# Vision-transformer layer with windowed attention and a routed expert FFN

A Trainium2 kernel in raw Bass, and a series of changes to it. Each change is traced through the code, then its result is given.

Setup blocks split the weights into high and low fp16 parts, and `nc.Fori(0, STEPS)` then runs 32 trips over pairs of images. In a trip, projections come first, and a loop of `PIPE` steps then pipelines 64 attention units. TensorE makes scores, transposes and value products in PSUM banks. VectorE finds row minima and low parts, ScalarE does exponentials and high parts, and GpSimd divides. SP stacks queries and keys by DMA, and counted semaphores order the use of buffers, slots and banks.

## The inputs

The reference program's inputs, by name, type and shape:

~~~text
x: float32 [64, 3, 224, 224]
cls_tok: float32 [1, 1, 192]
L0_tok_W_proj: float32 [192, 768]
L0_tok_b_proj: float32 [192]
L0_attn_wq: float32 [4, 192, 192]
L0_attn_wk: float32 [4, 192, 192]
L0_attn_wv: float32 [4, 192, 192]
L0_attn_wo: float32 [4, 192, 192]
L0_attn_w_gate: float32 [192, 768]
L0_attn_w_up: float32 [192, 768]
L0_ffn_gate_w: float32 [192, 4]
L0_ffn_gate_b: float32 [4]
L0_ffn_gate_center: float32 [4]
L0_ffn_w1: float32 [4, 192, 768]
L0_ffn_b1: float32 [4, 768]
L0_ffn_w2: float32 [4, 768, 192]
L0_ffn_b2: float32 [4, 192]
~~~

## The kernel

This version passes the check below. Parts that the changes do not touch are left out, as marked.

~~~python
from contextlib import ExitStack
import concourse.bass as bass
from concourse import mybir
F32 = mybir.dt.float32
F16 = mybir.dt.float16
ALU = mybir.AluOpType
ACT = mybir.ActivationFunctionType
AX_X = mybir.AxisListType.X
IMGS = 64
PAIR = 2
STEPS = IMGS // PAIR
TOK = 197
TP = PAIR * TOK
D = 192
KB = 96
DB = D // KB
PATCH = 768
PKT = PATCH // 128
E = 4
HD = 16
G = E * D // KB
HG = KB // HD
HU = HG // 2
HP = HG // 2
KS, QS = 3, 2
VW = 2 * HD + 1
WIN = 64
HID = 768
HM = HID // 128
ROWS = (128, TOK - 128)
QW = (0, 128)
KW0 = (0, TOK - 2 * 69)
KWN = (128, 138)
UNITS = G * 8
WSCALE = 256.0
INV = 1.0 / WSCALE
DVE_SHIFTS = ()
MASKED = 61440.0
MASK_ID = 16384.0
LN_EPS = 1e-5
def tile_of(tt):
    half, img = tt // 2, tt % 2
    return half, img, TOK * img + 128 * half, ROWS[half]
def unit_of(u):
    return u // 8, u // 4 % 2, u // 2 % 2, u % 2
def twos_of(g):
    return [(0, 3, 3 * (g // 3), g % 3)] if g < 6 else [(0, 2, 6, g - 6), (2, 1, g, 2)]
def vit_layer(nc, x_t, wp, tok_bias, wqkv, wo, wgu, gate_w, gate_bc, w1, b1, w2, b2, ident, mask_id,
              masks, out):
    with ExitStack() as ctx:
        def sb(name, shape, dt=F32):
            return ctx.enter_context(nc.sbuf_tensor(name, shape, dt))
        def sem(name):
            return ctx.enter_context(nc.semaphore(name))
# ... lines 55 to 76 left out
        veps = sb("veps", [128, 4])
        rstd = sb("rstd", [128, 4])
        power = sb("power", [128, 4])
        qt_f, kt_f = sb("qt_f", [128, 2 * G * TP], F16), sb("kt_f", [128, 2 * G * TP], F16)
        stacks_f = sb("stacks_f", [128, (KS * HG + QS * HP) * TP], F16)
        v_f = sb("v_f", [128, PAIR * 3 * E * 12 * VW], F16)
        qt = qt_f[0:KB].rearrange("p (g s t) -> p g s t", s=2, g=G)
        kt = kt_f[0:KB].rearrange("p (g s t) -> p g s t", s=2, g=G)
        ot = qt_f[:].rearrange("p (e c t) -> p e c t", e=E, c=4)
        kst = stacks_f[:, 0:KS * HG * TP].rearrange("p (b h t) -> p b h t", b=KS, h=HG)
        qst = stacks_f[:, KS * HG * TP:].rearrange("p (b h t) -> p b h t", b=QS, h=HP)
        v = v_f[:].rearrange("p (i n h c) -> p i n h c", i=PAIR, n=3, h=E * 12)
        XR, PR = 3, 4
        p_s = sb("p_s", [128, XR * HU * KWN[1]])
        sig = p_s[:, 0:4 * D].rearrange("p (t d) -> p t d", t=4)
        smin = sb("smin", [128, XR, HU])
        pt_f = sb("pt_f", [128, PR * 2 * HU * KWN[1]], F16)
        pt = pt_f[:].rearrange("p (r s n) -> p r s n", r=PR, s=2)
        gated = pt_f[:, 0:8 * D].bitcast(F32).rearrange("p (t d) -> p t d", t=4)
        o_raw = sb("o_raw", [128, 2, PAIR, HG, VW])
        o_rcp = sb("o_rcp", [128, 2, PAIR, HG, 1])
        o_e = sb("o_e", [128, 2, 4, 256])
# ... lines 99 to 103 left out
        GR = 3
# ... lines 105 to 109 left out
        bank = [ctx.enter_context(nc.psum_tensor(f"bank{n}", [128, 512], F32)) for n in range(8)]
# ... lines 111 to 122 left out
        S = {n: sem(n) for n in names}
# ... lines 124 to 132 left out
        def flat(t, part, rows):
            a = t[0:rows, part]
            n = len(a.shape)
            return a if n == 2 else a.rearrange({3: "p a b -> p (a b)", 4: "p a b c -> p (a b c)"}[n])
# ... lines 137 to 148 left out
        D_PASSES = ((0, 0, 0), (0, 0, 1), (1, 0, 0), (0, 1, 2), (1, 1, 2))
        def product(psum, passes):
            for n, (stat, mov) in enumerate(passes):
                mm = nc.tensor.matmul(psum, stat, mov, start=(n == 0), stop=(n == len(passes) - 1))
            return mm
        PATCH_BANK, PATCH_PARTS = 7, 3
        def patch_psum(tt):
            return bank[PATCH_BANK][0:tile_of(tt)[3], D * (tt % 2):D * (tt % 2) + D]
        def patch_part(pe, n):
# ... lines 158 to 166 left out
            if part == PATCH_PARTS - 1:
                mm.then_inc(S["patch_mm"], 1)
        def turn(pe, z, ready, b0, done):
            for tt in range(4):
                _, _, c0, rows = tile_of(tt)
                if ready:
                    pe.wait_ge(S[ready], tt + 1)
                for blk in range(2):
                    mm = nc.tensor.transpose(bank[b0 + blk][:, c0:c0 + rows],
                                             z[0:rows, tt, 128 * blk:128 * blk + 128], ident_s[0:rows, 0:rows])
            mm.then_inc(S[done], 1)
        def high_of(act, b0, target, done, his):
            act.wait_ge(S[done], 1)
            for blk in range(2):
                nc.scalar.copy(target[:, 2 * blk, :], bank[b0 + blk][:, 0:TP]).then_inc(S[his], 1)
        def low_of(dve, b0, target, his, los):
            dve.wait_ge(S[his], 1)
            nc.vector.tensor_tensor(target[:, 1, :], bank[b0][:, 0:TP], target[:, 0, :],
                                    ALU.subtract).then_inc(S[los], 1)
            dve.wait_ge(S[his], 2)
            nc.vector.tensor_tensor(target[64:128, 2, :], bank[b0 + 1][64:128, 0:TP], target[64:128, 2, :],
                                    ALU.subtract).then_inc(S[los], 1)
        class Chain:
            def __init__(self, dve):
                self.dve, self.n = dve, 0
# ... lines 192 to 195 left out
        def moments(chain, src, tt):
            half, img, _, rows = tile_of(tt)
            chain(nc.vector.bn_stats(stats[0:rows, tt, :], src[0:rows, tt, :]))
            chain(nc.vector.bn_aggr(mv[0:rows, tt, :], stats[0:rows, tt, :]))
            if img == 1:
                nc.vector.tensor_scalar(veps[0:rows, 2 * half:2 * half + 2], mv[0:rows, tt - 1:tt + 1, 1],
                                        LN_EPS, None, ALU.add).then_inc(S["var_ready"], 1)
        def inverse_std(pool, times):
            for half in range(2):
                t0, rows = 2 * half, ROWS[half]
                pool.wait_ge(S["var_ready"], 2 * times + half + 1)
                nc.gpsimd.tensor_tensor(rstd[0:rows, t0:t0 + 2], veps[0:rows, t0:t0 + 2],
                                        power[0:rows, t0:t0 + 2], ALU.pow).then_inc(S["rstd_ready"], 1)
        def normalise(dve, times, src, z, ready, tt):
            half, _, _, rows = tile_of(tt)
            dve.wait_ge(S["rstd_ready"], 2 * times + half + 1)
            for z0, z_n, s0 in ((0, D, 0), (D, 64, 128)):
                ins = nc.vector.tensor_scalar(z[0:rows, tt, z0:z0 + z_n], src[0:rows, tt, s0:s0 + z_n],
                                              mv[0:rows, tt, 0:1], rstd[0:rows, tt:tt + 1], ALU.subtract,
                                              ALU.mult)
            ins.then_inc(S[ready], 1)
# ... lines 217 to 255 left out
        def copy_onehot(dve):
            dve.wait_ge(S["oht_mm"], 1)
            nc.vector.tensor_copy(oht[:], bank[7][0:E, 0:TP]).then_inc(S["oht_ready"], 1)
        def bias2(pe):
            pe.wait_ge(S["oht_ready"], 1)
# ... lines 261 to 266 left out
        def add_bias2(dve):
            for half in range(2):
                rows, t0 = ROWS[half], 2 * half
                dve.wait_ge(S["b2_mm"], half + 1)
                nc.vector.tensor_tensor(acc[0:rows, t0:t0 + 2, :], h[0:rows, t0:t0 + 2, :],
                                        bank[6 + half][0:rows, 0:2 * D].rearrange("p (t d) -> p t d", t=2),
                                        ALU.add).then_inc(S["acc_ready"], 1)
        HID_BANK, OUT_BANK, EARLY = 6, 4, 2
# ... lines 275 to 302 left out
        def gelu(act, a):
# ... lines 304 to 307 left out
            nc.scalar.activation(gel[:, a % GR, :], bank[HID_BANK + a % 2][:, 0:TP], ACT.Gelu,
                                 bias=b1_s[:, e, m:m + 1], scale=INV).then_inc(S["gel_ready"], 1)
        def hidden_high(eng, copy, a):
            e, m = divmod(a, HM)
            if m == 0 and e >= 1:
                eng.wait_ge(S["ffn_mm"], 4 * e)
            eng.wait_ge(S["gel_ready"], a + 1)
            copy(ht[:, 0, m, :], gel[:, a % GR, :]).then_inc(S["ht_hi"], 1)
        def experts_act(act):
            for a in range(HM * E):
                gelu(act, a)
                if a < HM:
                    hidden_high(act, nc.scalar.copy, a)
        def low_on_dve(a):
            return a >= HM and a % 2 == 1
        def wait_low(eng, a):
            done = S["ht_lo_dve" if low_on_dve(a) else "ht_lo"]
            eng.wait_ge(done, sum(low_on_dve(n) == low_on_dve(a) for n in range(a + 1)))
        def hidden_low(eng, tensor_tensor, a):
            eng.wait_ge(S["ht_hi"], a + 1)
            tensor_tensor(ht[:, 1, a % HM, :], gel[:, a % GR, :], ht[:, 0, a % HM, :], ALU.subtract
                          ).then_inc(S["ht_lo_dve" if low_on_dve(a) else "ht_lo"], 1)
        def experts_pool(pool, e):
            for a in range(HM * e, HM * e + HM):
                if not low_on_dve(a):
                    hidden_low(pool, nc.gpsimd.tensor_tensor, a)
# ... lines 334 to 341 left out
        def add_expert(dve, b):
# ... lines 343 to 346 left out
            nc.vector.scalar_tensor_tensor(out=acc[0:rows, tt, :], in0=bank[OUT_BANK + b % 2][0:rows, 0:D],
                                           scalar=onehot_inv[0:rows, tt, e:e + 1], in1=acc[0:rows, tt, :],
                                           op0=ALU.mult, op1=ALU.add).then_inc(S["acc_ready"], 1)
        def store(sp, pair):
            for tt in range(4):
                half, img, _, rows = tile_of(tt)
                sp.wait_ge(S["acc_ready"], 2 + 4 * (E - 1) + tt + 1)
                sp.dma_start(out[pair, img, 128 * half:128 * half + rows, :],
                             acc[0:rows, tt, :]).then_inc(y_out, 16)
        with nc.Block() as block:
            @block.sync
            def _(sp):
                sp.dma_start(x_raw, x_t[0]).then_inc(x_in, 16)
                consts = [(ident_s, ident), (mask_id_s, mask_id), (masks_s, masks),
                          (tok_bias_s, tok_bias), (b1_s, b1)]
                sp.dma_start(gate_bc_s[:], gate_bc).then_inc(y_out, 16)
                sp.dma_start(wo_raw, wo).then_inc(const_in, 16)
                sp.dma_start(wgu_raw, wgu).then_inc(const_in, 16)
                for n, (stage, c0, cols, rows, src, _, _, free) in enumerate(splits):
                    if free:
                        sp.wait_ge(split_lo, free)
                    sp.dma_start(stage[0:rows, c0:c0 + cols], src).then_inc(stage_in, 16)
                    sp.wait_ge(stage_in, 16 * (n + 1))
                for dst, src in consts:
                    sp.dma_start(dst[:], src).then_inc(const_in, 16)
                sp.wait_ge(const_in, 16 * (2 + len(consts)))
            @block.scalar
            def _(act):
                for n, (stage, c0, cols, rows, _, target, scale, _) in enumerate(splits):
                    act.wait_ge(stage_in, 16 * (n + 1))
                    nc.scalar.activation(target(0), stage[0:rows, c0:c0 + cols], ACT.Copy,
                                         scale=scale).then_inc(split_hi, 1)
                for g in range(2 * E):
                    act.wait_ge(merge_mm, g + 1)
                    nc.scalar.activation(wgu_s[:, 0, g, :], bank[g][:, 0:2 * D], ACT.Copy,
                                         scale=WSCALE).then_inc(split_hi, 1)
                act.wait_ge(x_in, 16)
                nc.scalar.copy(x_s[:, 0], x_raw).then_inc(split_hi, 1)
            @block.vector
            def _(dve):
                for n, (stage, c0, cols, rows, _, target, scale, _) in enumerate(splits):
                    dve.wait_ge(split_hi, n + 1)
                    nc.vector.scalar_tensor_tensor(out=target(1), in0=stage[0:rows, c0:c0 + cols],
                                                   scalar=scale, in1=target(0), op0=ALU.mult,
                                                   op1=ALU.subtract).then_inc(split_lo, 1)
                for g in range(2 * E):
                    dve.wait_ge(split_hi, len(splits) + g + 1)
                    nc.vector.scalar_tensor_tensor(out=wgu_s[:, 1, g, :], in0=bank[g][:, 0:2 * D],
                                                   scalar=WSCALE, in1=wgu_s[:, 0, g, :], op0=ALU.mult,
                                                   op1=ALU.subtract).then_inc(split_lo, 1)
                dve.wait_ge(split_hi, len(splits) + 2 * E + 1)
                nc.vector.tensor_tensor(x_s[:, 1], x_raw, x_s[:, 0], ALU.subtract).then_inc(split_lo, 1)
                dve.wait_ge(split_lo, 4)
                nc.vector.memset(v[:, :, :, :, 2 * HD:VW], 1.0)
                nc.vector.memset(power[:], -0.5)
                for e in range(E):
                    nc.vector.memset(rank_s[:, e:e + 1], float(E - e))
            @block.tensor
            def _(pe):
                pe.wait_ge(const_in, 16 * 2)
                for g in range(2 * E):
                    e, i0 = g // 2, g % 2 * 128
                    for k in range(DB):
                        mm = nc.tensor.matmul(bank[g][:, 0:2 * D], wo_raw[:, k, e, i0:i0 + 128],
                                              wgu_raw[:, e * DB + k, :], start=(k == 0), stop=(k == DB - 1))
                    mm.then_inc(merge_mm, 1)
        with nc.Block() as block:
            @block.sync
            def _(sp):
                sp.dma_start(x_raw, x_t[1]).then_inc(x_in, 16)
            @block.tensor
            def _(pe):
                for n in range(4 * PATCH_PARTS):
                    patch_part(pe, n)
                turn(pe, z, "z1_ready", 4, "z1t_mm")
            @block.scalar
            def _(act):
                high_of(act, 4, zt1, "z1t_mm", "z1t_hi")
            @block.gpsimd
            def _(pool):
                inverse_std(pool, 0)
            @block.vector
            def _(dve):
                nc.vector.memset(stacks_f[:], 0.0)
                chain = Chain(dve)
                for half in range(2):
                    dve.wait_ge(S["patch_mm"], 2 * half + 2)
                    add_token_bias(half).then_inc(S["embedded"], 1)
                    dve.wait_ge(S["embedded"], half + 1)
                    for img in range(PAIR):
                        moments(chain, h_next, 2 * half + img)
                for tt in range(4):
                    normalise(dve, 0, h_next, z, "z1_ready", tt)
                low_of(dve, 4, zt1, "z1t_hi", "z1t_lo")
                dve.wait_ge(S["z1t_mm"], 1)
                nc.vector.memset(z[:], 0.0)
                nc.vector.memset(h[:], 0.0)
# ... lines 444 to 448 left out
        def last_use(b):
            return max(n for n in range(len(proj)) if n % PB == b) + 1
# ... lines 451 to 455 left out
        def proj_target(n, part):
            kind, j = proj[n]
            if kind == "v":
                half, img, _, rows = tile_of(j // 2)
                return v[0:rows, img, 2 * half, 24 * (j % 2):24 * (j % 2) + 24, part * HD:part * HD + HD]
            return (kt if kind == "k" else qt)[:, j, part, :]
        def proj_src(n):
            p = proj_psum(n)
            return p.rearrange("p (h d) -> p h d", d=HD) if proj[n][0] == "v" else p
        def proj_scale(n):
            return -INV * HD ** -0.5 if proj[n][0] == "q" else INV
        def projected(g):
            return 2 * 3 if g < 3 else len(proj)
        def stacks_done(g):
            return sum(16 * 9 * len(twos_of(n)) for n in range(g % 3, g + 1, 3))
        def queries_left(e):
            return [g for g in range(2 * e + 2, G)
                    if any(j0 <= j < j0 + n for _, n, j0, _ in twos_of(g) for j in (2 * e, 2 * e + 1))]
        SR, TR = 3, 3
        T_BANK, O_BANK, OT_BANK = SR, SR + TR, 7
        GU_BANKS = [u % SR for u in range(UNITS - SR, UNITS)] + [T_BANK] * (SR == 3)
        def o_bank(rows):
            return bank[O_BANK][0:rows, 0:PAIR * HG * VW].rearrange("p (i h c) -> p i h c", i=PAIR, h=HG)
        def p_slot(u):
            c0 = u % XR * HU * KWN[1]
            return p_s[0:ROWS[unit_of(u)[1]], c0:c0 + HU * KWN[unit_of(u)[1]]]
        def split_heads(ap):
            return ap.rearrange("p (h k) -> p h k", h=HU)
        def shift_on_dve(u):
            return u % 4 in DVE_SHIFTS
        LAG_T, LAG_HI, LAG_LO, LAG_PV = 2, 3, 4, 5
        LAG_OC, LAG_OR = 6, 7
        OT_STEP, OT_GAP, OT_HI, OT_LO = 25, 3, 1, 2
        PATCH_STEP, PATCH_GAP, PATCH_LAG = 6, 2, 2
        GU_STEPS = {64: 0, 66: 1, 69: 2, 70: 3}
        LN_STEPS = (66, 68)
        PIPE = 16 * (E - 1) + OT_STEP + OT_GAP + OT_LO + 1
        def window_at(s, lag):
            u = s - lag
            return u // 4 if 0 <= u < UNITS and u % 4 == 3 else None
        def patch_at(s):
            n, half = s - PATCH_STEP, 2 * PATCH_PARTS
            if 0 <= n < half:
                return n
            return n - PATCH_GAP if half <= n - PATCH_GAP < 2 * half else None
        def turned_at(s):
            e, left = divmod(s - OT_STEP, 16)
            return (e, left // OT_GAP) if 0 <= e < E and left in (0, OT_GAP) else None
        with nc.Fori(0, STEPS) as i:
            with nc.Block(no_gpsimd_drain=True) as block:
                @block.sync
                def _(sp):
                    def stack_queries(g):
                        sp.wait_ge(S["proj_lo"], projected(g))
                        if g >= QS:
                            sp.wait_ge(S["scores_mm"], 8 * (g - QS + 1))
                        for two, n, j0, p in twos_of(g):
                            for b in range(3):
                                sp.dma_start(qst[32 * b:32 * b + 32, g % QS, two:two + n],
                                             qt[32 * p:32 * p + 32, j0:j0 + n, (0, 0, 1)[b]]
                                             ).then_inc(S[f"stacked{g % 3}"], 16)
                    def stack_keys(g):
                        sp.wait_ge(S["proj_lo"], projected(g))
                        if g >= KS:
                            sp.wait_ge(S["scores_mm"], 8 * (g - KS + 1))
                        for two, n, j0, p in twos_of(g):
                            for b in range(3):
                                for a in range(2):
                                    r0, k0, h0 = 32 * b + HD * a, 32 * p + HD * a, 2 * two + a
                                    sp.dma_start(kst[r0:r0 + HD, g % KS, h0:h0 + 2 * n - 1:2],
                                                 kt[k0:k0 + HD, j0:j0 + n, (0, 1, 0)[b]]
                                                 ).then_inc(S[f"stacked{g % 3}"], 16)
                    stack_queries(0)
                    stack_keys(0)
                    for img in range(PAIR):
                        sp.wait_ge(S["proj_lo"], v_first + 2 * img + 2)
                        sp.dma_start(v[0:69, img, 1], v[KW0[1]:128, img, 0]).then_inc(S["v_dup"], 16)
                    stack_keys(1)
                    for g in range(1, G):
                        stack_queries(g)
                        if g + 1 < G:
                            stack_keys(g + 1)
                    sp.wait_ge(S["ffn_mm"], 4 * E)
                    sp.dma_start(x_raw, x_t[(i + 2) % STEPS]).then_inc(x_in, 16)
                    store(sp, (i + (STEPS - 1)) % STEPS)
                @block.tensor
                def _(pe):
                    turn(pe, z, None, 6, "z2t_mm")
                    for n, (kind, j) in enumerate(proj):
                        if n == AT_LOGITS:
                            pe.wait_ge(S["z2t_lo"], 2)
# ... lines 547 to 551 left out
                        if n >= PB:
                            pe.wait_ge(S["proj_lo"], n - PB + 1)
                        if kind == "v":
                            _, _, c0, rows = tile_of(j // 2)
# ... lines 556 to 563 left out
                    def scores(u):
# ... lines 565 to 567 left out
                        if u % 8 == 0:
                            pe.wait_ge(S[f"stacked{g % 3}"], stacks_done(g))
                        if u >= SR:
                            pe.wait_ge(S["p_ready"], u - SR + 1)
                        else:
                            pe.wait_ge(S["proj_lo"], last_use(u))
                        ps = bank[u % SR][0:rows, 0:HU * kn]
                        m0 = half * HU * KWN[0]
                        nc.tensor.matmul(ps, mask_id_s[:, 0:rows], masks_s[:, m0:m0 + HU * kn],
                                         start=True, stop=False)
                        for two, j0, j1 in ((0, 0, 2), (1, 2, 3)) if hh == 0 else ((1, 0, 1), (2, 1, 3)):
                            h0 = HU * hh
                            mm = nc.tensor.matmul(ps[:, j0 * kn:j1 * kn], qst[:, g % QS, two, q0:q0 + rows],
                                                  kst[:, g % KS, h0 + j0:h0 + j1, k0:k0 + kn],
                                                  start=False, stop=(j1 == HU))
                        mm.then_inc(S["scores_mm"], 1)
                    def turn_p(u):
                        _, half, _, _ = unit_of(u)
                        rows, kn, nk = ROWS[half], KWN[half], (128, 69)[half]
                        pe.wait_ge(S["p_ready"], u + 1)
                        if u >= TR:
                            pe.wait_ge(S["pt_lo"], u - TR + 1)
                        else:
                            pe.wait_ge(S["proj_lo"], last_use(T_BANK + u))
                        for b in range(HU * kn // nk):
                            mm = nc.tensor.transpose(bank[T_BANK + u % TR][0:nk, b * nk:b * nk + rows],
                                                     p_slot(u)[:, b * nk:b * nk + nk],
                                                     ident_s[0:rows, 0:rows])
                        mm.then_inc(S["pt_mm"], 1)
                    def times_v(u):
                        g, half, hh, img = unit_of(u)
                        w = u // 4
                        rows, nk = ROWS[half], (128, 69)[half]
                        pe.wait_ge(S["pt_lo"], u + 1)
                        if u == 0:
                            pe.wait_ge(S["acc_ready"], 2)
                        if u == 4:
                            pe.wait_ge(S["v_dup"], 32)
                        if u % 4 == 0 and w >= 1:
                            pe.wait_ge(S["o_copied"], w)
                        for j in range(HU):
                            head = HG * g + HU * hh + j
                            passes = []
                            for b in range(1 + half):
                                c = ((1 + half) * j + b) * nk
                                passes += [(pt[0:nk, u % PR, s, c:c + rows], v[0:nk, img, half + b, head, :])
                                           for s in range(2)]
                            mm = product(o_bank(rows)[:, img, HU * hh + j, :], passes)
                        mm.then_inc(S["pv_mm"], 1)
                    def turn_o(e, blk):
                        pe.wait_ge(S["o_ready"], 4 * e + 4)
                        if 2 * e + blk > 0:
                            pe.wait_ge(S["ot_lo"], 2 * e + blk)
                        if e == 0:
                            pe.wait_ge(S["embedded"], 2)
                        for tt in range(4):
                            _, _, c0, rows = tile_of(tt)
                            mm = nc.tensor.transpose(bank[OT_BANK][:, c0:c0 + rows],
                                                     o_e[0:rows, e % 2, tt, 128 * blk:128 * blk + 128],
                                                     ident_s[0:rows, 0:rows])
                        mm.then_inc(S["ot_mm"], 1)
                    def gate_up(tt, experts):
                        _, _, c0, rows = tile_of(tt)
                        passes = [(ot[:, e, zi, c0:c0 + rows], wgu_s[:, s, 2 * e + blk, :])
                                  for e in range(E) for s, blk, zi in D_PASSES]
                        for n in range(len(D_PASSES) * experts[0], len(D_PASSES) * (experts[-1] + 1)):
                            mm = nc.tensor.matmul(bank[GU_BANKS[tt]][0:rows, 0:2 * D], *passes[n],
                                                  start=(n == 0), stop=(n == len(passes) - 1))
                        return mm
                    for s in range(PIPE):
# ... lines 638 to 651 left out
                        tt = GU_STEPS.get(s)
                        if tt is not None:
                            if tt == 0:
                                pe.wait_ge(S["ot_lo"], 2 * (E - 1))
                            if tt < SR:
                                pe.wait_ge(S["p_ready"], UNITS - SR + tt + 1)
                            else:
                                pe.wait_ge(S["pt_lo"], UNITS)
                            gate_up(tt, range(0, E - 1))
                    turn(pe, z, "z1_ready", OUT_BANK, "z1t_mm")
                    pe.wait_ge(S["ot_lo"], 2 * E)
                    for tt in range(4):
                        gate_up(tt, range(E - 1, E)).then_inc(S["gu_mm"], 1)
                    pe.wait_ge(S["z1t_lo"], 2)
                    experts_pe(pe)
                @block.scalar
                def _(act):
                    high_of(act, 6, zt2, "z2t_mm", "z2t_hi")
                    for n in range(len(proj)):
                        act.wait_ge(S["proj_mm"], n + 1)
                        nc.scalar.activation(proj_target(n, 0), proj_src(n), ACT.Copy,
                                             scale=proj_scale(n)).then_inc(S["proj_hi"], 1)
                        if n == PB:
                            act.wait_ge(x_in, 16 * i + 32)
                            nc.scalar.copy(x_s[:, 0], x_raw).then_inc(S["x_hi"], 1)
                    for s in range(PIPE):
                        u = s - LAG_HI
                        if 0 <= u < UNITS:
                            half = unit_of(u)[1]
                            nk, n = (128, 69)[half], HU * KWN[half]
                            act.wait_ge(S["pt_mm"], u + 1)
                            if u >= PR:
                                act.wait_ge(S["pv_mm"], u - PR + 1)
                            nc.scalar.copy(pt[0:nk, u % PR, 0, 0:n], bank[T_BANK + u % TR][0:nk, 0:n]
                                           ).then_inc(S["pt_hi"], 1)
                        if s < UNITS:
                            half = unit_of(s)[1]
                            rows, kn = ROWS[half], KWN[half]
                            if shift_on_dve(s):
                                act.wait_ge(S["shifted"], 1 + sum(shift_on_dve(j) for j in range(s)))
                                ins = nc.scalar.activation(p_slot(s), p_slot(s), ACT.Exp, scale=-1.0)
                            else:
                                act.wait_ge(S["min_ready"], s + 1)
                                if s >= XR:
                                    act.wait_ge(S["pt_mm"], s - XR + 1)
                                for j in range(HU):
                                    ins = nc.scalar.activation(
                                        p_slot(s)[:, j * kn:j * kn + kn], bank[s % SR][0:rows, j * kn:j * kn + kn],
                                        ACT.Exp, scale=-1.0, bias=smin[0:rows, s % XR, j:j + 1])
                            ins.then_inc(S["p_ready"], 1)
                        if turned_at(s - OT_HI):
                            e, blk = turned_at(s - OT_HI)
                            for g in queries_left(e):
                                act.wait_ge(S[f"stacked{g % 3}"], stacks_done(g))
                            act.wait_ge(S["ot_mm"], 2 * e + blk + 1)
                            nc.scalar.copy(ot[:, e, 2 * blk, :], bank[OT_BANK][:, 0:TP]
                                           ).then_inc(S["ot_hi"], 1)
                    high_of(act, OUT_BANK, zt1, "z1t_mm", "z1t_hi")
                    for tt in range(4):
                        rows = tile_of(tt)[3]
                        act.wait_ge(S["gu_mm"], tt + 1)
                        nc.scalar.activation(sig[0:rows, tt, :], bank[GU_BANKS[tt]][0:rows, 0:D], ACT.Exp,
                                             scale=-INV).then_inc(S["sig_ready"], 1)
                    experts_act(act)
                @block.gpsimd
                def _(pool):
                    def divide(w):
                        half, g = w % 2, w // 2
                        e, gp, rows = g // 2, g % 2, ROWS[half]
                        o = o_e[0:rows, e % 2, 2 * half:2 * half + 2]
                        mine = o[:, :, KB * gp:KB * gp + KB].rearrange("p t (h d) -> p t h d", d=HD)
                        pool.wait_ge(S["o_copied"], w + 1)
                        if e >= 2 and gp == 0:
                            pool.wait_ge(S["ot_mm"], 2 * (e - 1))
                        nc.gpsimd.tensor_tensor(mine, o_raw[0:rows, w % 2, :, :, 0:HD],
                                                o_raw[0:rows, w % 2, :, :, HD:2 * HD],
                                                ALU.add).then_inc(S["o_summed"], 1)
                        pool.wait_ge(S["o_summed"], w + 1)
                        pool.wait_ge(S["o_rcp_ready"], w + 1)
                        rcp = o_rcp[0:rows, w % 2]
                        if gp == 1:
                            twice = o[:, :, D:256].rearrange("p t (h d) -> p t h d", d=HD)
                            nc.gpsimd.tensor_tensor(twice, mine[:, :, 2:HG], rcp[:, :, 2:HG].broadcast_to(
                                [rows, PAIR, HG - 2, HD]), ALU.mult).then_inc(S["o_twice"], 1)
                            pool.wait_ge(S["o_twice"], 2 * e + half + 1)
                        nc.gpsimd.tensor_tensor(mine, mine, rcp.broadcast_to([rows, PAIR, HG, HD]),
                                                ALU.mult).then_inc(S["o_ready"], 1)
                    pool.wait_ge(S["x_hi"], 1)
                    nc.gpsimd.tensor_tensor(x_s[:, 1], x_raw, x_s[:, 0], ALU.subtract).then_inc(S["x_lo"], 1)
                    pool.wait_ge(S["acc_ready"], 2)
                    nc.gpsimd.tensor_copy(h[:, 0:2], h_next[:, 0:2])
                    nc.gpsimd.tensor_copy(h[0:ROWS[1], 2:4], h_next[0:ROWS[1], 2:4]).then_inc(S["h_moved"], 1)
                    for w in range(2 * G - 2):
                        divide(w)
                    inverse_std(pool, 0)
                    divide(2 * G - 2)
                    divide(2 * G - 1)
                    experts_pool(pool, 0)
                    inverse_std(pool, 1)
                    for e in range(1, E):
                        experts_pool(pool, e)
                @block.vector
                def _(dve):
                    chain = Chain(dve)
                    low_of(dve, 6, zt2, "z2t_hi", "z2t_lo")
                    for n in range(len(proj)):
                        dve.wait_ge(S["proj_hi"], n + 1)
                        nc.vector.scalar_tensor_tensor(out=proj_target(n, 1), in0=proj_src(n),
                                                       scalar=proj_scale(n), in1=proj_target(n, 0),
                                                       op0=ALU.mult, op1=ALU.subtract).then_inc(S["proj_lo"], 1)
                        if n == AT_CHOOSE:
                            choose(dve, chain)
                        if n == AT_ONEHOT + 1:
                            copy_onehot(dve)
                        if n == AT_ADD2:
                            dve.wait_ge(y_out, 64 * i + 16)
                            add_bias2(dve)
                    shifts = 0
                    for s in range(PIPE):
                        w = window_at(s, LAG_OC)
                        if w is not None:
                            rows = ROWS[w % 2]
                            dve.wait_ge(S["pv_mm"], 4 * w + 4)
                            if w >= 2:
                                dve.wait_ge(S["o_ready"], w - 1)
                            nc.vector.tensor_copy(o_raw[0:rows, w % 2], o_bank(rows)).then_inc(S["o_copied"], 1)
                        if s < UNITS:
                            half = unit_of(s)[1]
                            rows, kn = ROWS[half], KWN[half]
                            ps = split_heads(bank[s % SR][0:rows, 0:HU * kn])
                            least = smin[0:rows, s % XR, :]
                            dve.wait_ge(S["scores_mm"], s + 1)
                            nc.vector.tensor_reduce(least, ps, AX_X, ALU.min).then_inc(S["min_ready"], 1)
                            if shift_on_dve(s):
                                dve.wait_ge(S["min_ready"], s + 1)
                                if s >= XR:
                                    dve.wait_ge(S["pt_mm"], s - XR + 1)
                                nc.vector.tensor_tensor(split_heads(p_slot(s)), ps,
                                                        least.unsqueeze(2).broadcast_to([rows, HU, kn]),
                                                        ALU.subtract).then_inc(S["shifted"], 1)
                        u = s - LAG_LO
                        if 0 <= u < UNITS:
                            half = unit_of(u)[1]
                            nk, n = (128, 69)[half], HU * KWN[half]
                            dve.wait_ge(S["pt_hi"], u + 1)
                            nc.vector.tensor_tensor(pt[0:nk, u % PR, 1, 0:n], bank[T_BANK + u % TR][0:nk, 0:n],
                                                    pt[0:nk, u % PR, 0, 0:n], ALU.subtract
                                                    ).then_inc(S["pt_lo"], 1)
                        w = window_at(s, LAG_OR)
                        if w is not None:
                            rows = ROWS[w % 2]
                            dve.wait_ge(S["o_copied"], w + 1)
                            if w >= 2:
                                dve.wait_ge(S["o_ready"], w - 1)
                            nc.vector.reciprocal(o_rcp[0:rows, w % 2], o_raw[0:rows, w % 2, :, :, 2 * HD:VW]
                                                 ).then_inc(S["o_rcp_ready"], 1)
                        n = patch_at(s - PATCH_LAG)
                        if n is not None and (n + 1) % (2 * PATCH_PARTS) == 0:
                            half = n // (2 * PATCH_PARTS)
                            if half == 0:
                                dve.wait_ge(S["h_moved"], 1)
                            dve.wait_ge(S["patch_mm"], 2 * half + 2)
                            add_token_bias(half).then_inc(S["embedded"], 1)
                        if s == LN_STEPS[0]:
                            dve.wait_ge(S["embedded"], 2)
                            for tt in range(4):
                                moments(chain, h_next, tt)
                        if s == LN_STEPS[1]:
                            for tt in range(4):
                                normalise(dve, 0, h_next, z, "z1_ready", tt)
                        if turned_at(s - OT_LO):
                            e, blk = turned_at(s - OT_LO)
                            r0, third = ((0, 1), (64, 2))[blk]
                            dve.wait_ge(S["ot_hi"], 2 * e + blk + 1)
                            nc.vector.tensor_tensor(ot[r0:128, e, third, :], bank[OT_BANK][r0:128, 0:TP],
                                                    ot[r0:128, e, 2 * blk, :], ALU.subtract
                                                    ).then_inc(S["ot_lo"], 1)
                    low_of(dve, OUT_BANK, zt1, "z1t_hi", "z1t_lo")
                    for tt in range(4):
                        rows = tile_of(tt)[3]
                        sg, gu, gu_psum = sig[0:rows, tt, :], gated[0:rows, tt, :], bank[GU_BANKS[tt]]
                        dve.wait_ge(S["sig_ready"], tt + 1)
                        chain(nc.vector.tensor_scalar(sg, sg, 1.0, None, ALU.add))
                        chain(nc.vector.reciprocal(sg, sg))
                        chain(nc.vector.scalar_tensor_tensor(out=gu, in0=gu_psum[0:rows, 0:D], scalar=INV,
                                                             in1=sg, op0=ALU.mult, op1=ALU.mult))
                        chain(nc.vector.scalar_tensor_tensor(out=gu, in0=gu_psum[0:rows, D:2 * D],
# ... lines 839 to 847 left out
        with nc.Block() as block:
            @block.sync
            def _(sp):
                store(sp, STEPS - 1)
                sp.wait_ge(y_out, 64 * STEPS + 80)
            @block.tensor
            def _(pe):
                turn(pe, z, None, 6, "z2t_mm")
                pe.wait_ge(S["z2t_lo"], 2)
                logits()
                turn_onehot(pe)
                bias2(pe)
                pe.wait_ge(S["acc_ready"], 2)
                experts_pe(pe)
            @block.scalar
            def _(act):
                high_of(act, 6, zt2, "z2t_mm", "z2t_hi")
                experts_act(act)
            @block.gpsimd
            def _(pool):
                for e in range(E):
                    experts_pool(pool, e)
            @block.vector
            def _(dve):
                low_of(dve, 6, zt2, "z2t_hi", "z2t_lo")
                choose(dve, Chain(dve))
                copy_onehot(dve)
                dve.wait_ge(y_out, 64 * STEPS + 16)
                add_bias2(dve)
                for e in range(E):
                    experts_dve(dve, e)
def layouts(x, cls_tok, L0_tok_W_proj, L0_tok_b_proj, L0_attn_wq, L0_attn_wk, L0_attn_wv, L0_attn_wo,
# ... lines 880 to 883 left out
    def rows(a, kb):
        return a.reshape(-1, kb, *a.shape[1:]).swapaxes(0, 1)
    def packed(a):
        return np.stack([a[0:128], np.concatenate([a[128:D], a[128:D]])], 1)
# ... lines 888 to 905 left out
    for half in range(2):
# ... lines 907 to 909 left out
        masks.append(np.tile(m, (1, HU)))
# ... lines 911 to 928 left out
def kernel(**inputs):
# ... lines 930 to 934 left out
    args = {n: nc.dram_tensor(f"{n}_dram", a.shape, mybir.dt.from_np(a.dtype), kind="ExternalInput").ap()
            for n, a in arrays.items()}
    out = nc.dram_tensor("out_dram", (STEPS, PAIR, TOK, D), F32, kind="ExternalOutput").ap()
# ... lines 938 to 941 left out
~~~

## The check

Each version is built for the chip and then run in the instruction-level simulator with its race detector on. The run must end, and the outputs must be finite and agree with the reference within bounds. A version can fail by a data race (a PSUM bank conflict among them), a semaphore race, a deadlock, NaN or inf, wrong values, a read of memory that it has not written, or a refusal by the build. The simulator fills memory that was never written with NaN and refuses most reads of bytes that still belong to an earlier tile.

## Change 1, to the kernel above

~~~diff
--- before.py
+++ after.py
@@ -34,7 +34,7 @@
 UNITS = G * 8
 WSCALE = 256.0
 INV = 1.0 / WSCALE
-DVE_SHIFTS = ()
+DVE_SHIFTS = (3,)
 MASKED = 61440.0
 MASK_ID = 16384.0
 LN_EPS = 1e-5
@@ -464,8 +464,6 @@
             return p.rearrange("p (h d) -> p h d", d=HD) if proj[n][0] == "v" else p
         def proj_scale(n):
             return -INV * HD ** -0.5 if proj[n][0] == "q" else INV
-        def projected(g):
-            return 2 * 3 if g < 3 else len(proj)
         def stacks_done(g):
             return sum(16 * 9 * len(twos_of(n)) for n in range(g % 3, g + 1, 3))
         def queries_left(e):
@@ -505,36 +503,27 @@
             with nc.Block(no_gpsimd_drain=True) as block:
                 @block.sync
                 def _(sp):
-                    def stack_queries(g):
-                        sp.wait_ge(S["proj_lo"], projected(g))
+                    def stack(g):
+                        sp.wait_ge(S["proj_lo"], len(proj) if g >= 3 else 2 * 3)
                         if g >= QS:
                             sp.wait_ge(S["scores_mm"], 8 * (g - QS + 1))
+                        done = S[f"stacked{g % 3}"]
                         for two, n, j0, p in twos_of(g):
+                            js = slice(j0, j0 + n)
                             for b in range(3):
+                                q_part, k_part = ((0, 0), (0, 1), (1, 0))[b]
                                 sp.dma_start(qst[32 * b:32 * b + 32, g % QS, two:two + n],
-                                             qt[32 * p:32 * p + 32, j0:j0 + n, (0, 0, 1)[b]]
-                                             ).then_inc(S[f"stacked{g % 3}"], 16)
-                    def stack_keys(g):
-                        sp.wait_ge(S["proj_lo"], projected(g))
-                        if g >= KS:
-                            sp.wait_ge(S["scores_mm"], 8 * (g - KS + 1))
-                        for two, n, j0, p in twos_of(g):
-                            for b in range(3):
+                                             qt[32 * p:32 * p + 32, js, q_part]).then_inc(done, 16)
                                 for a in range(2):
                                     r0, k0, h0 = 32 * b + HD * a, 32 * p + HD * a, 2 * two + a
                                     sp.dma_start(kst[r0:r0 + HD, g % KS, h0:h0 + 2 * n - 1:2],
-                                                 kt[k0:k0 + HD, j0:j0 + n, (0, 1, 0)[b]]
-                                                 ).then_inc(S[f"stacked{g % 3}"], 16)
-                    stack_queries(0)
-                    stack_keys(0)
+                                                 kt[k0:k0 + HD, js, k_part]).then_inc(done, 16)
+                    stack(0)
                     for img in range(PAIR):
                         sp.wait_ge(S["proj_lo"], v_first + 2 * img + 2)
                         sp.dma_start(v[0:69, img, 1], v[KW0[1]:128, img, 0]).then_inc(S["v_dup"], 16)
-                    stack_keys(1)
                     for g in range(1, G):
-                        stack_queries(g)
-                        if g + 1 < G:
-                            stack_keys(g + 1)
+                        stack(g)
                     sp.wait_ge(S["ffn_mm"], 4 * E)
                     sp.dma_start(x_raw, x_t[(i + 2) % STEPS]).then_inc(x_in, 16)
                     store(sp, (i + (STEPS - 1)) % STEPS)
@@ -675,6 +664,13 @@
                             act.wait_ge(x_in, 16 * i + 32)
                             nc.scalar.copy(x_s[:, 0], x_raw).then_inc(S["x_hi"], 1)
                     for s in range(PIPE):
+                        w = window_at(s, LAG_OC)
+                        if w is not None:
+                            rows = ROWS[w % 2]
+                            act.wait_ge(S["pv_mm"], 4 * w + 4)
+                            if w >= 2:
+                                act.wait_ge(S["o_ready"], w - 1)
+                            nc.scalar.copy(o_raw[0:rows, w % 2], o_bank(rows)).then_inc(S["o_copied"], 1)
                         u = s - LAG_HI
                         if 0 <= u < UNITS:
                             half = unit_of(u)[1]
@@ -768,13 +764,6 @@
                             add_bias2(dve)
                     shifts = 0
                     for s in range(PIPE):
-                        w = window_at(s, LAG_OC)
-                        if w is not None:
-                            rows = ROWS[w % 2]
-                            dve.wait_ge(S["pv_mm"], 4 * w + 4)
-                            if w >= 2:
-                                dve.wait_ge(S["o_ready"], w - 1)
-                            nc.vector.tensor_copy(o_raw[0:rows, w % 2], o_bank(rows)).then_inc(S["o_copied"], 1)
                         if s < UNITS:
                             half = unit_of(s)[1]
                             rows, kn = ROWS[half], KWN[half]
~~~

The change moves the score shift of every fourth unit to VectorE, merges `stack_queries` and `stack_keys` into one `stack`, and moves the `o_raw` copy from VectorE to ScalarE. Two things are to be checked: whether `p_slot(s)` is written by VectorE only after its previous `turn_p` and read only after `shifted`, and whether ScalarE's waits on `pv_mm` and `o_ready` before `o_copied` form no cycle.

`DVE_SHIFTS = (3,)` selects the 16 units with `s % 4 == 3`. With `XR` 3, `p_slot(s)` last held unit s - 3. VectorE waits `S["pt_mm"], s - XR + 1`, raised by the last transpose of `turn_p(s - 3)`, and TensorE completes matmuls in program order (the Trainium skill, "TensorE: Matmul & The Clock Gate"). ScalarE waits `shifted` at 1 for s = 3, 2 for s = 7, one increment each. `turn_p(s)` waits `p_ready` s + 1, behind the in-place exponential.

The copy of window w stands in ScalarE step 4w + 9. Its `pv_mm` 4w + 4 needs `pt_lo` from VectorE step 4w + 7, `pt_hi` from ScalarE step 4w + 6 and `p_ready` from step 4w + 3. Its `o_ready` w - 1 needs `divide(w - 2)`, fed by ScalarE step 4w + 1 and VectorE step 4w + 2. All lie earlier, so no cycle forms.

`stack(g)` still issues nine transfers per entry of `twos_of(g)`, as `stacks_done` counts. Its wait, 8(g - 1), names groups through g - 2, stacked before it.

Verdict: it passes the check.

Result: the version passed the check.

## Change 2, on top of change 1

~~~diff
--- before.py
+++ after.py
@@ -805,17 +805,17 @@
                             dve.wait_ge(S["embedded"], 2)
                             for tt in range(4):
                                 moments(chain, h_next, tt)
-                        if s == LN_STEPS[1]:
+                        if s == UNITS + 2:
                             for tt in range(4):
                                 normalise(dve, 0, h_next, z, "z1_ready", tt)
-                        if turned_at(s - OT_LO):
-                            e, blk = turned_at(s - OT_LO)
+                        if turned_at(s):
+                            e, blk = turned_at(s)
                             r0, third = ((0, 1), (64, 2))[blk]
                             dve.wait_ge(S["ot_hi"], 2 * e + blk + 1)
                             nc.vector.tensor_tensor(ot[r0:128, e, third, :], bank[OT_BANK][r0:128, 0:TP],
                                                     ot[r0:128, e, 2 * blk, :], ALU.subtract
                                                     ).then_inc(S["ot_lo"], 1)
-                    low_of(dve, OUT_BANK, zt1, "z1t_hi", "z1t_lo")
+                    low_of(dve, T_BANK + 1, zt1, "z1t_hi", "z1t_lo")
                     for tt in range(4):
                         rows = tile_of(tt)[3]
                         sg, gu, gu_psum = sig[0:rows, tt, :], gated[0:rows, tt, :], bank[GU_BANKS[tt]]
~~~

The change runs VectorE's `ot` subtraction at `turned_at(s)` and `normalise` at step `UNITS + 2`, and writes `OUT_BANK` as `T_BANK + 1` in `low_of`. Two things are to be checked: whether ScalarE can raise `ot_hi` without a `min_ready` that VectorE gives only in a later step, and whether `rstd_ready` can be raised while VectorE waits in `normalise`.

`turned_at(25)` is `(0, 0)`, so VectorE's step 25 now ends in `dve.wait_ge(S["ot_hi"], 2 * e + blk + 1)`, a wait for 1. ScalarE raises `ot_hi` under `turned_at(s - OT_HI)`, in its step 26, below the exponential of unit 26. As 26 % 4 is 2, that unit is not shifted on VectorE, and the exponential waits `min_ready` 27. VectorE raises one `min_ready` per step: 26 of them through step 25, the 27th in step 26.

VectorE in step 25 thus waits for ScalarE's step 26, which waits for VectorE's step 26. `pt_lo` stops too: step 25 handled unit 21 and left it at 22, while `turn_p(25)` and `times_v(22)` need 23, so TensorE halts as well.

At the second place, `normalise` in step 66 needs `rstd_ready`. GpSimd raises it after `divide(13)`, fed by ScalarE step 61 and VectorE step 62, and after `var_ready` from `moments`, printed above `normalise`. That wait could be met, but is never reached. `T_BANK + 1` equals `OUT_BANK`, both 4.

Verdict: it deadlocks.

Result: the version deadlocked.

~~~text
DeadlockException: Deadlock detected!
simulate(): machine quiescent with 45 timeline(s) still parked — deadlock:
  core 0 I-1295: parked on DeviceAcquire { device: Engine { engine: PE, component: WAIT_STAGE }, role: OTHER, parts: DeviceParts { mask: 65535, mode: 0 } }
  core 0 I-1295: parked on SemWait { wait: SyncWait { sync_type: semaphore, id: 132, ant_name: Some("pt_lo"), wait_mode: sem_ge_imm, wait_value: Some(23), wait_reg: None }, receive_overhead_ns: 29 }
  core 0 I-1296: parked on DeviceAcquire { device: Engine { engine: PE, component: WAIT_STAGE }, role: OTHER, parts: DeviceParts { mask: 65535, mode: 0 } }
  core 0 I-1297: parked on DeviceAcquire { device: Engine { engine: PE, component: WAIT_STAGE }, role: OTHER, parts: DeviceParts { mask: 65535, mode: 0 } }
[cut]
~~~

## Change 3, on top of change 1

~~~diff
--- before.py
+++ after.py
@@ -83,8 +83,8 @@
         qt = qt_f[0:KB].rearrange("p (g s t) -> p g s t", s=2, g=G)
         kt = kt_f[0:KB].rearrange("p (g s t) -> p g s t", s=2, g=G)
         ot = qt_f[:].rearrange("p (e c t) -> p e c t", e=E, c=4)
-        kst = stacks_f[:, 0:KS * HG * TP].rearrange("p (b h t) -> p b h t", b=KS, h=HG)
-        qst = stacks_f[:, KS * HG * TP:].rearrange("p (b h t) -> p b h t", b=QS, h=HP)
+        kst = stacks_f[0:KB, 0:KS * HG * TP].rearrange("p (b h t) -> p b h t", b=KS, h=HG)
+        qst = stacks_f[0:KB, KS * HG * TP:].rearrange("p (b h t) -> p b h t", b=QS, h=HP)
         v = v_f[:].rearrange("p (i n h c) -> p i n h c", i=PAIR, n=3, h=E * 12)
         XR, PR = 3, 4
         p_s = sb("p_s", [128, XR * HU * KWN[1]])
@@ -427,7 +427,7 @@
                 inverse_std(pool, 0)
             @block.vector
             def _(dve):
-                nc.vector.memset(stacks_f[:], 0.0)
+                nc.vector.memset(kst, 0.0)
                 chain = Chain(dve)
                 for half in range(2):
                     dve.wait_ge(S["patch_mm"], 2 * half + 2)
~~~

The change cuts the `kst` and `qst` views to the first `KB` partitions and clears only `kst` instead of all of `stacks_f`. Two things are to be checked: whether the stacking DMAs write every `qst` element that `scores` reads before it is read, and whether every `kst` row those DMAs leave unwritten within the contraction is still zero.

For each entry of `twos_of(g)` the queries go to `qst[32 * b:32 * b + 32, g % QS, two:two + n]` with b from 0 to 2, which is rows 0 to 95 and every token. The entries cover `two` 0, 1 and 2: one entry with n = 3 for g < 6, otherwise n = 2 and n = 1. This is all of the slot within the new view. `scores` waits `S[f"stacked{g % 3}"], stacks_done(g)` at the first unit of a group, and that sum counts nine transfers of 16 per entry, so every read follows its write.

The keys of head `2 * two + a` go to rows `32 * b + HD * a`, 16 rows in each block of 32. The other 16 rows of that block belong to the other parity of head and are never a target for this one, in any slot, group or trip. `nc.vector.memset(kst, 0.0)` clears rows 0 to 95 of all three slots and six heads in a block before the loop, so these rows stay zero.

Rows 96 to 127 lie outside both views. Both operands of the product contract over the same 96 partitions, so uncleared bytes there are not read.

Verdict: it passes the check.

Result: the version passed the check.

## Change 4, to the kernel above

~~~diff
--- before.py
+++ after.py
@@ -789,7 +789,7 @@
                                 nc.vector.tensor_tensor(split_heads(p_slot(s)), ps,
                                                         least.unsqueeze(2).broadcast_to([rows, HU, kn]),
                                                         ALU.subtract).then_inc(S["shifted"], 1)
-                        u = s - LAG_LO
+                        u = s - LAG_T
                         if 0 <= u < UNITS:
                             half = unit_of(u)[1]
                             nk, n = (128, 69)[half], HU * KWN[half]
@@ -805,7 +805,7 @@
                                 dve.wait_ge(S["o_ready"], w - 1)
                             nc.vector.reciprocal(o_rcp[0:rows, w % 2], o_raw[0:rows, w % 2, :, :, 2 * HD:VW]
                                                  ).then_inc(S["o_rcp_ready"], 1)
-                        n = patch_at(s - PATCH_LAG)
+                        n = patch_at(s - 1)
                         if n is not None and (n + 1) % (2 * PATCH_PARTS) == 0:
                             half = n // (2 * PATCH_PARTS)
                             if half == 0:
~~~

The change runs VectorE's low-part subtraction into `pt` at `LAG_T` instead of `LAG_LO`, and its `add_token_bias` one step after the last patch part instead of two. Two things are to be checked: whether ScalarE can raise `pt_hi` for unit `s - LAG_T` without work VectorE issues later, and whether `patch_mm` and `h_moved` can be reached before VectorE's later steps.

VectorE's step s now waits `pt_hi` s - 1, which ScalarE raises as the first work of its step s + 1. ScalarE's step s before it needs `min_ready` s + 1, raised by VectorE in step s above the subtraction. The copy needs `turn_p(s - 2)`, which waits `p_ready` s - 1 from ScalarE step s - 2 and `pt_lo` s - 4 from VectorE step s - 3. It also needs `times_v(s - 6)`, which waits `pt_lo` s - 5 from VectorE step s - 4. A first unit 4w waits `o_copied` w, raised at the top of VectorE step 4w + 5. In steps 16e + 26 and 16e + 29 ScalarE also waits for `turn_o`, whose `o_ready` 4e + 4 is fed by VectorE steps 16e + 21 and 16e + 22, and whose `ot_lo` 2e + 1, for `blk` 1, comes from VectorE step 16e + 27. None of this lies behind the subtraction.

`patch_at(s - 1)` is 5 in step 12 and 11 in step 20. `h_moved` needs `x_hi` and `acc_ready` 2, both raised in the projection loops. The last parts fall in steps 11 and 19. By then `times_v(6)` and `times_v(14)` need `pt_lo` 7 and 15, from VectorE steps 8 and 16, and `o_copied` 1 and 3 come from steps 9 and 17. `embedded` reaches 2 in step 20, before `turn_o` at 25.

Verdict: it passes the check.

Result: the version passed the check.

## Change 5, on top of change 1

~~~diff
--- before.py
+++ after.py
@@ -647,7 +647,13 @@
                             else:
                                 pe.wait_ge(S["pt_lo"], UNITS)
                             gate_up(tt, range(0, E - 1))
-                    turn(pe, z, "z1_ready", OUT_BANK, "z1t_mm")
+                        if 0 <= s - LAG_T < UNITS:
+                            turn_p(s - LAG_T)
+                        if 0 <= s - LAG_PV < UNITS:
+                            times_v(s - LAG_PV)
+                        if turned_at(s):
+                            turn_o(*turned_at(s))
+                    turn(pe, z, "z1_ready", T_BANK + 1, "z1t_mm")
                     pe.wait_ge(S["ot_lo"], 2 * E)
                     for tt in range(4):
                         gate_up(tt, range(E - 1, E)).then_inc(S["gu_mm"], 1)
~~~

The change adds calls of `turn_p`, `times_v` and `turn_o` after the `gate_up` block of each TensorE step, and writes `OUT_BANK` as `T_BANK + 1` in `turn`. Two things are to be checked: whether each of the three runs exactly once per unit or block, so that `pt_mm`, `pv_mm` and `ot_mm` match their waits, and whether `T_BANK + u % TR` is rewritten only after its readers finish.

`turn_p` raises `pt_mm` once per call, and ScalarE waits `S["pt_mm"], u + 1` for u up to 63. The version it starts from ends its run, so it already makes those 64 calls in each trip. The diff adds a call for every unit and removes none, so each unit is transposed twice. The counts stop naming units: the two calls for unit 0 alone bring `pt_mm` to 2.

Unit 0 uses bank 3, as `T_BANK` is 3. Whichever call comes first raises `pt_mm` to 1 and releases ScalarE's copy of 384 columns from that bank. The second call waits `p_ready` 1 and `proj_lo`, both already reached, and writes three transposes over the same 128 partitions. The guard `pe.wait_ge(S["pt_lo"], u - TR + 1)` names unit u - 3 and is skipped for u < 3, so nothing holds the second call behind the copy.

A TensorE write and a ScalarE read of one bank are left unordered, which the Trainium skill's "PSUM — Partial Sum Buffer" page names as a collision. The count fault is met only from unit 1 on. `T_BANK + 1` is still bank 4.

Verdict: it fails with a data race.

Result: the version failed with a data race.

~~~text
PsumBankConflict: PSUM bank conflict (core 0): Activation READ(bank3) and the earlier PE WRITE(bank3) both use PSUM bank 3, partitions 0-31, and nothing orders them: the earlier instruction is PE instruction #271 and engine Activation is only synchronized with PE instructions through #268. Two engines may not access one 2048-byte PSUM bank within the same 32-partition quadrant at the same time, reads included and whether or not their bytes overlap (here partitions 0-127 on PE and 0-127 on Activation): the bank is one single-ported RAM per partition and the hardware does not arbitrate. On trn2 the NEFF runs to completion and NRT reports TRAINIUM_NC_ERROR_TYPE_PSUM_COLLISION (NRT_EXEC_COMPLETED_WITH_ERR, code 1004), a colliding read can return corrupted data and a colliding Activation or DVE write is mostly dropped; measured for every pairing of a PE write, an Activation read or write and a DVE read or write in one block, clean across quadrants and across banks. Order the two with a semaphore wait, or put them on different banks. (neuron-cc's scheduler fences such pairs, in a pass concourse does not run; Tile serializes the accesses to each PSUM bank.)
[cut]
~~~

## Change 6, on top of change 1

~~~diff
--- before.py
+++ after.py
@@ -671,7 +671,7 @@
                             if w >= 2:
                                 act.wait_ge(S["o_ready"], w - 1)
                             nc.scalar.copy(o_raw[0:rows, w % 2], o_bank(rows)).then_inc(S["o_copied"], 1)
-                        u = s - LAG_HI
+                        u = s - LAG_T
                         if 0 <= u < UNITS:
                             half = unit_of(u)[1]
                             nk, n = (128, 69)[half], HU * KWN[half]
@@ -695,8 +695,8 @@
                                         p_slot(s)[:, j * kn:j * kn + kn], bank[s % SR][0:rows, j * kn:j * kn + kn],
                                         ACT.Exp, scale=-1.0, bias=smin[0:rows, s % XR, j:j + 1])
                             ins.then_inc(S["p_ready"], 1)
-                        if turned_at(s - OT_HI):
-                            e, blk = turned_at(s - OT_HI)
+                        if turned_at(s):
+                            e, blk = turned_at(s)
                             for g in queries_left(e):
                                 act.wait_ge(S[f"stacked{g % 3}"], stacks_done(g))
                             act.wait_ge(S["ot_mm"], 2 * e + blk + 1)
~~~

The change runs ScalarE's copy into `pt` at `LAG_T` instead of `LAG_HI`, and its copy into `ot` at `turned_at(s)` instead of one step later. Two things are to be checked: whether TensorE can raise `pt_mm` for unit `s - LAG_T` without a `p_ready` or `o_copied` that ScalarE issues afterwards, and whether `ot_mm` and the `stacked` counts for `queries_left(e)` are reachable at that step.

ScalarE's step s now waits `pt_mm` s - 1 and, from unit 4 on, `pv_mm` s - 5. `turn_p(s - 2)` waits `p_ready` s - 1, from ScalarE step s - 2, and `pt_lo` s - 4, from VectorE step s - 1. That step takes `pt_hi` from ScalarE step s - 3. `times_v(s - 6)` waits `pt_lo` s - 5, from VectorE step s - 2. A first unit 4w waits `o_copied` w, raised at the top of ScalarE step 4w + 5. With `LAG_PV` 5 that unit belongs to the same step, where the `pt` copy stands below. No wait needs later ScalarE work.

`turned_at(s)` holds at 16e + 25 and 16e + 28. `turn_o` needs `o_ready` 4e + 4, fed by ScalarE step 16e + 21 and VectorE step 16e + 22. For e = 3 GpSimd's `inverse_std` also needs `moments` in VectorE step 66, before 73. For `blk` 1 it needs `ot_lo` 2e + 1, from VectorE step 16e + 27. `embedded` is 2 after VectorE step 21. `queries_left` gives [2], [4, 5] and two empty lists; `stack(2)` waits `scores_mm` 8 and `stack(5)` waits 32, before steps 25 and 41.

Verdict: it passes the check.

Result: the version passed the check.
